# Full graph-attention layer kernel: pre-norm, projection, rank-one leaky-ReLU attention through two masked fp16 accumulations, final layer norm and residual, hand-synchronised over five engines

A Trainium2 kernel in raw Bass, reviewed for correctness before it was run.

## The reference

~~~python
import numpy as np
import jax
import jax.numpy as jnp
def _softmax(x, axis=-1):
    return jax.nn.softmax(x, axis=axis)
def _gelu(x):
    return jax.nn.gelu(x, approximate=True)
def _silu(x):
    return jax.nn.silu(x)
def _sigmoid(x):
    return jax.nn.sigmoid(x)
def _layernorm(x, axis=-1, eps=1e-05):
    m = jnp.mean(x, axis=axis, keepdims=True)
    v = jnp.var(x, axis=axis, keepdims=True)
    return (x - m) / jnp.sqrt(v + eps)
def _scatter_add(tgt, idx, src, axis=0):
    return tgt.at[idx].add(src)
def _segment_sum(src, seg, n):
    return jax.ops.segment_sum(src, seg, n)
kernel_name = 'mk_adj_preln_d1_adj_r2_0e4020'
def setup_inputs(seed: int=0):
    np.random.seed(seed)
    _w = jnp.asarray
    def _rec_inputs():
        import jax
        import jax.numpy as jnp
        _gk = jax.random.key(seed)
        x = -0.000929 + 1 * jax.random.normal(jax.random.fold_in(_gk, 1), (8192, 128), jnp.float32)
        _a = jax.random.bernoulli(jax.random.fold_in(_gk, 2), 0.000976562, (8192, 8192))
        _a = jnp.logical_or(_a, jnp.swapaxes(_a, -1, -2))
        _a = jnp.logical_or(_a, jnp.eye(8192, dtype=bool))
        _af = _a.astype(jnp.float32)
        adj = _af
        return (x, adj)
    x, adj = _rec_inputs()
    def _L0_gnn_setup():
        import jax, jax.numpy as jnp
        import numpy as np
        ALPHA = 0.2
        NEG_INF = -9000000000000000.0
        LN_EPS = 1e-05
        N = 2048
        IN_F = 128
        OUT_F = 128
        HEADS = 4
        HEAD_DIM = OUT_F // HEADS
        EDGE_PROB = 0.02
        key = jax.random.key(seed)
        kx, ka, kw, kav = jax.random.split(key, 4)
        x = jax.random.normal(kx, (N, IN_F), dtype=jnp.float32)
        adj = jax.random.bernoulli(ka, EDGE_PROB, (N, N)).astype(jnp.float32)
        adj = jnp.maximum(adj, jnp.eye(N, dtype=jnp.float32))
        def xavier(k, shape, gain=1.414):
            fan_in, fan_out = (shape[0], shape[1])
            bound = gain * np.sqrt(6.0 / (fan_in + fan_out))
            return jax.random.uniform(k, shape, jnp.float32, -bound, bound)
        W = xavier(kw, (IN_F, OUT_F))
        a = xavier(kav, (2 * HEAD_DIM, 1))
        gamma = jnp.ones((OUT_F,), dtype=jnp.float32)
        beta = jnp.zeros((OUT_F,), dtype=jnp.float32)
        return {'x': x, 'adj': adj, 'W': W, 'a': a, 'gamma': gamma, 'beta': beta}
    _L0_gnn_all = _L0_gnn_setup()
    _L0_gnn_in = {k: v for k, v in _L0_gnn_all.items() if k in ('W', 'a', 'gamma', 'beta')}
    del _L0_gnn_all
    return {'x': x, 'adj': adj, 'L0_gnn_W': _L0_gnn_in['W'], 'L0_gnn_a': _L0_gnn_in['a'], 'L0_gnn_gamma': _L0_gnn_in['gamma'], 'L0_gnn_beta': _L0_gnn_in['beta']}
def reference(x, adj, L0_gnn_W, L0_gnn_a, L0_gnn_gamma, L0_gnn_beta):
    import jax
    import jax.numpy as jnp
    def _L0_gnn_ref(x, adj, W, a, gamma, beta):
        import jax, jax.numpy as jnp
        import numpy as np
        ALPHA = 0.2
        NEG_INF = -9000000000000000.0
        LN_EPS = 1e-05
        N = 2048
        IN_F = 128
        OUT_F = 128
        HEADS = 4
        HEAD_DIM = OUT_F // HEADS
        EDGE_PROB = 0.02
        n = x.shape[0]
        head_dim = a.shape[0] // 2
        heads = W.shape[1] // head_dim
        h = (x @ W).reshape(n, heads, head_dim)
        src = jnp.einsum('nhd,d->nh', h, a[:head_dim, 0])
        dst = jnp.einsum('nhd,d->nh', h, a[head_dim:, 0])
        e = src[:, :, None] + dst.T[None, :, :]
        e = jnp.where(e > 0, e, ALPHA * e)
        mask = adj[:, None, :] > 0
        e = jnp.where(mask, e, NEG_INF)
        attn = jax.nn.softmax(e, axis=-1)
        out = jnp.einsum('nhm,mhd->nhd', attn, h)
        out = out.reshape(n, heads * head_dim)
        mu = jnp.mean(out, axis=-1, keepdims=True)
        var = jnp.var(out, axis=-1, keepdims=True)
        out = (out - mu) / jnp.sqrt(var + LN_EPS) * gamma + beta
        return out
    h = jnp.maximum(_layernorm(x, axis=-1), 0.0)
    x = x + _L0_gnn_ref(h, adj, L0_gnn_W, L0_gnn_a, L0_gnn_gamma, L0_gnn_beta)
    return x
_drawn_inputs = setup_inputs
def setup_inputs(seed=0):
    import zlib
    import numpy as np
    out = dict(_drawn_inputs(seed))
    spreads = {'L0_gnn_gamma': (1.0, 0.2), 'L0_gnn_beta': (0.0, 0.1)}
    factors = {}
    for name, (base, spread) in spreads.items():
        noise = np.random.default_rng([zlib.crc32(name.encode()), seed]).standard_normal(out[name].shape)
        drawn = base * np.exp(spread * noise) if base else spread * noise
        out[name] = jnp.asarray(drawn.astype(out[name].dtype))
    for name, factor in factors.items():
        out[name] = (out[name] * factor).astype(out[name].dtype)
    return out
~~~

## The kernel

A first version; none has passed the check yet.

The kernel normalises and projects all nodes, then splits exp(leaky(s+d)) into a part for positive edges and a part for negative edges, so attention becomes masked matmuls of 0/±1 masks with precomputed fp16 high and low weights. Adjacency tiles are loaded as fp32, turned on the tensor engine through their upper bf16 halves, and made into masks by the vector and scalar engines. Six PSUM banks hold the sums for 512 rows at a time. GpSimd finishes each block with the softmax division, layer norm and residual while the next block runs.

~~~python
import math
import concourse.bass as bass
from concourse import mybir
from contextlib import ExitStack
RMAX = bass.bass_isa.ReduceOp.max
def kernel_body(nc, x, adj, W, a, gamma, beta, out):
    fp32 = mybir.dt.float32
    bf16 = mybir.dt.bfloat16
    fp16 = mybir.dt.float16
    ALU = mybir.AluOpType
    ACT = mybir.ActivationFunctionType
    AX = mybir.AxisListType
    P = 128
    N, F = x.shape
    HD = a.shape[0] // 2
    H = W.shape[1] // HD
    HA = HD + 1
    NT = N // P
    EPS = 1e-5
    SLOPE = 0.2
    PG = 8
    PSTEPS = NT // PG
    IB = 4
    BI = IB * P
    BLOCKS = N // BI
    CJ = 2
    LJ = 4
    NBUF = 4
    CPL = LJ // CJ
    BODY = NBUF * CPL
    CHUNKS = NT // CJ
    BODIES = CHUNKS // BODY
    WC = 4 * HA
    SCALE = 10 * math.log(2.0)
    LO = 2048.0
    ZH = H - 1
    ctx = ExitStack()
    with ctx:
        def sb(name, shape, dt):
            return ctx.enter_context(nc.sbuf_tensor(name, shape, dt))
        def sem(name):
            return ctx.enter_context(nc.semaphore(name))
        weights = sb("weights", [P, NT, H, WC], fp16)
        adj_in = sb("adj_in", [P, NBUF, IB, LJ * P], fp32)
        maskA = sb("maskA", [P, 2, CJ, BI], fp16)
        maskB = sb("maskB", [P, 2, H, CJ, BI], fp16)
        below = sb("below", [P, 2, ZH, CJ, BI], bf16)
        s_rows = sb("s_rows", [P, 2, H, BI], fp32)
        hbig = sb("hbig", [P, NT * H * HA], fp32)
        haug = hbig[:, :].rearrange("p (t h c) -> p t h c", h=H, c=HA)
        sd = sb("sd", [P, 2 * H, NT], fp32)
        negd = sb("negd", [P, NT, H], fp32)
        coefU = sb("coefU", [P, NT, H], fp32)
        coefV = sb("coefV", [P, NT, H], fp32)
        expU = sb("expU", [P, NT, H], fp32)
        expV = sb("expV", [P, NT, H], fp32)
        ident = sb("ident", [P, P], fp32)
        ident16 = sb("ident16", [P, P], bf16)
        ones = sb("ones", [P, P], fp32)
        zero16 = sb("zero16", [1, 512], fp16)
        gam = sb("gam", [P, F], fp32)
        bet = sb("bet", [P, F], fp32)
        small = sb("small", [P, 64], fp32)
        hsum = sb("hsum", [P, H * HA], fp32)
        zf = below[:, :, :, :, :].bitcast(fp32).rearrange("p a b c d -> p (a b c d)")
        bf = maskB[:, :, :, :, :].bitcast(fp32).rearrange("p a b c d -> p (a b c d)")
        xin = bf[:, 0:2 * PG * F].rearrange("p (s t f) -> p s t f", s=2, f=F)
        hn = bf[:, 2 * PG * F:4 * PG * F].rearrange("p (s t f) -> p s t f", s=2, f=F)
        hnT = zf[:, 0:PG * P].rearrange("p (t n) -> p t n", n=P)
        o = PG * P
        Wsb = zf[:, o:o + F]
        WT = zf[:, o + F:o + 2 * F]
        WA = zf[:, o + 2 * F:o + 2 * F + 2 * H]
        Asd = zf[:, o + 2 * F + 2 * H:o + 2 * F + 4 * H]
        o += 2 * F + 4 * H
        stats = zf[:, o:o + PG * 6].rearrange("p (t c) -> p t c", c=6)
        mv = zf[:, o + PG * 6:o + PG * 10].rearrange("p (s t c) -> p s t c", s=2, c=2)
        o += PG * 10
        rstd = zf[:, o:o + 2 * PG].rearrange("p (s t) -> p s t", s=2)
        nmr = zf[:, o + 2 * PG:o + 4 * PG].rearrange("p (s t) -> p s t", s=2)
        vpe = zf[:, o + 4 * PG:o + 5 * PG]
        gate = sb("gate", [P, 1], fp32)
        epsc = sb("epsc", [P, PG], fp32)[:, :]
        inv_lo = sb("inv_lo", [P, 1], fp32)[:, :]
        expo = small[:, 48:56]
        mone = small[:, 32:48]
        o += 5 * PG
        assert o <= zf.shape[1]
        WG = 4
        WSTEPS = NT // WG
        XN = WG * H * HA
        xw = [bf[:, k * XN:(k + 1) * XN].rearrange("p (t h c) -> p t h c", h=H, c=HA) for k in range(2)]
        srow_st = bf[:, 2 * XN:2 * XN + 2 * P].rearrange("p (k n) -> p k n", n=P)
        o = 2 * XN + 2 * P
        yv = bf[:, o:o + 2 * NT * H].rearrange("p (k h t) -> p k h t", h=H, k=2)
        o += 2 * NT * H
        hpart = bf[:, o:o + H * HA]
        e = 0
        acc_sb = hbig[:, 0:IB * H * WC].rearrange("p (i h c) -> p i h c", h=H, c=WC)
        e += IB * H * WC
        uu = hbig[:, e:e + IB * H * HA].rearrange("p (i h c) -> p i h c", h=H, c=HA)
        e += IB * H * HA
        vv = hbig[:, e:e + IB * H * HA].rearrange("p (i h c) -> p i h c", h=H, c=HA)
        e += IB * H * HA
        feat = hbig[:, e:e + IB * F].rearrange("p (i f) -> p i f", f=F)
        e += IB * F
        tree = hbig[:, e:e + IB * F].rearrange("p (i f) -> p i f", f=F)
        e += IB * F
        x_res = hbig[:, e:e + 2 * IB * F].rearrange("p (s i f) -> p s i f", s=2, f=F)
        e += 2 * IB * F
        yout = hbig[:, e:e + IB * F].rearrange("p (i f) -> p i f", f=F)
        e += IB * F
        sq = hbig[:, e:e + IB * F].rearrange("p (i f) -> p i f", f=F)
        e += IB * F
        lnst = hbig[:, e:e + 8 * IB].rearrange("p (k i) -> p k i", i=IB)
        e += 8 * IB
        e0 = hbig[:, e:e + IB * H].rearrange("p (i h) -> p i h", h=H)
        e += IB * H
        assert e <= NT * H * HA
        bank = [ctx.enter_context(nc.psum_tensor(f"bank{i}", [P, 512], fp32)) for i in range(8)]
        ptr = [bank[0], bank[1]]
        ph = [bank[2], bank[3]]
        psd = bank[4]
        pmisc = bank[5]
        accA = [bank[i][:, 0:3 * WC].rearrange("p (h c) -> p h c", c=WC) for i in range(IB)]
        accB = [bank[4 + i][:, 0:2 * WC].rearrange("p (i c) -> p i c", c=WC) for i in range(IB // 2)]
        turned = [bank[6 + s][:, :].bitcast(bf16).rearrange("p (u i) -> p u i", i=BI) for s in range(2)]
        def acc(it, h):
            return accA[it][:, h, :] if h < 3 else accB[it // 2][:, it % 2, :]
        s_dram = nc.dram_tensor("s_scratch", [H, N], fp32, kind="Internal").ap()
        consts_loaded = sem("consts_loaded")
        a_loaded = sem("a_loaded")
        consts_made = sem("consts_made")
        asd_clear = sem("asd_clear")
        wt_turned = sem("wt_turned")
        wt_copied = sem("wt_copied")
        wa_made = sem("wa_made")
        wa_copied = sem("wa_copied")
        x_loaded = [sem(f"x_loaded{i}") for i in range(2)]
        stats_made = sem("stats_made")
        moments_made = sem("moments_made")
        norm_made = sem("norm_made")
        hn_made = sem("hn_made")
        hn_turned = sem("hn_turned")
        hnT_copied = sem("hnT_copied")
        h_made = sem("h_made")
        h_copied = sem("h_copied")
        s_turned = sem("s_turned")
        s_copied = sem("s_copied")
        s_stored = sem("s_stored")
        col_max = sem("col_max")
        all_max = sem("all_max")
        bias_made = sem("bias_made")
        exps_made = sem("exps_made")
        expU_negated = sem("expU_negated")
        y_made = sem("y_made")
        coefs_made = sem("coefs_made")
        scaled = sem("scaled")
        hi_made = sem("hi_made")
        rest_made = sem("rest_made")
        lo_made = sem("lo_made")
        hsum_part = sem("hsum_part")
        hsum_made = sem("hsum_made")
        hsum_copied = sem("hsum_copied")
        adj_loaded = [sem(f"adj_loaded{i}") for i in range(NBUF)]
        rows_loaded = [sem(f"rows_loaded{i}") for i in range(2)]
        tile_turned = sem("tile_turned")
        maskA_made = sem("maskA_made")
        below_made = sem("below_made")
        masks_made = sem("masks_made")
        masks_used = sem("masks_used")
        acc_copied = sem("acc_copied")
        acc_read = sem("acc_read")
        pool_step = sem("pool_step")
        y_stored = sem("y_stored")
        block = ctx.enter_context(nc.Block())
        @block.sync
        def _(sp):
            sp.dma_start(Wsb, W).then_inc(consts_loaded, 16)
            sp.dma_start(gam[:, :], gamma.partition_broadcast(P)).then_inc(consts_loaded, 16)
            sp.dma_start(bet[:, :], beta.partition_broadcast(P)).then_inc(consts_loaded, 16)
            x_v = x.rearrange("(t p) f -> p t f", p=P)
            with sp.Fori(0, PSTEPS // 2) as n:
                for s in range(2):
                    sp.wait_ge(hn_made, n * 2 + (s + 1))
                    sp.dma_start(xin[:, s], x_v[:, bass.ds(n * (2 * PG) + s * PG, PG), :]).then_inc(x_loaded[s], 16)
            sp.wait_ge(s_copied, 1)
            sp.dma_start(s_dram.rearrange("(k h) (t p) -> (h t) k p", p=P, k=2), srow_st).then_inc(s_stored, 16)
            sp.wait_ge(s_stored, 16)
            adj_v = adj.rearrange("(b i p) j -> b p i j", i=IB, p=P)
            xr_v = x.rearrange("(b i p) f -> b p i f", i=IB, p=P)
            def block_loads(b, half):
                sp.wait_ge(acc_read, b + 1)
                sp.dma_start(s_rows[:, half], s_dram[:, bass.ds(b * BI, BI)].partition_broadcast(P)).then_inc(rows_loaded[half], 16)
                sp.dma_start(x_res[:, half], xr_v[b]).then_inc(rows_loaded[half], 16)
                with sp.Fori(0, BODIES) as q:
                    for k in range(NBUF):
                        sp.wait_ge(tile_turned, (b * BODIES + q) * BODY + (k + 1) * CPL)
                        sp.dma_start(adj_in[:, k], adj_v[b][:, :, bass.ds(q * (NBUF * LJ * P) + k * LJ * P, LJ * P)]).then_inc(adj_loaded[k], 16)
            sp.wait_ge(hsum_copied, 1)
            with sp.Fori(0, BLOCKS // 2) as bp:
                for half in range(2):
                    block_loads(bp * 2 + half, half)
        @block.gpsimd
        def _(pool):
            def chain():
                count = [0]
                def step(ins):
                    count[0] += 1
                    ins.then_inc(pool_step, 1)
                    pool.wait_ge(pool_step, count[0])
                return step
            pool.sem_inc(norm_made, 1)
            nc.gpsimd.memset(Asd, 0.0).then_inc(asd_clear, 1)
            nc.gpsimd.memset(ones[:, :], 1.0)
            nc.gpsimd.memset(zero16[:, :], 0.0)
            nc.gpsimd.memset(expo, -0.5)
            nc.gpsimd.memset(mone, -1.0)
            nc.gpsimd.memset(epsc, EPS)
            nc.gpsimd.memset(inv_lo, 1.0 / LO)
            nc.gpsimd.memset(haug[:, :, :, HD:HA], 1.0)
            nc.gpsimd.memset(ident[:, :], 0.0).then_inc(pool_step, 1)
            pool.wait_ge(pool_step, 1)
            nc.gpsimd.affine_select(out=ident[:, :], in_=ident[:, :], compare_op=ALU.not_equal, fill=1.0,
                                    base=0, pattern=[[-1, P]], channel_multiplier=1).then_inc(pool_step, 1)
            pool.wait_ge(pool_step, 2)
            pool.sem_clear(pool_step)
            nc.gpsimd.tensor_copy(ident16[:, :], ident[:, :]).then_inc(consts_made, 1)
            pool.wait_ge(asd_clear, 1)
            a_v = a.rearrange("(k d) o -> k d o", k=2)
            for h in range(H):
                for k in range(2):
                    pool.dma_start(Asd[h * HD:(h + 1) * HD, k * H + h:k * H + h + 1], a_v[k]).then_inc(a_loaded, 16)
            with pool.Fori(0, PSTEPS // 2) as n:
                for s in range(2):
                    st = n * 2 + s
                    pool.wait_ge(moments_made, st + 1)
                    pool.wait_ge(hn_made, st + 1)
                    step = chain()
                    step(nc.gpsimd.tensor_tensor(vpe, mv[:, s, :, 1], epsc, ALU.add))
                    step(nc.gpsimd.tensor_tensor(rstd[:, s], vpe, expo, ALU.pow))
                    step(nc.gpsimd.tensor_tensor(nmr[:, s], mv[:, s, :, 0], rstd[:, s], ALU.mult))
                    pool.sem_clear(pool_step)
                    nc.gpsimd.tensor_scalar(nmr[:, s], nmr[:, s], -1.0, None, ALU.mult).then_inc(norm_made, 1)
            pool.wait_ge(col_max, 3)
            nc.gpsimd.partition_all_reduce(small[:, 16:16 + 2 * H + 1], small[:, 0:2 * H + 1], P, RMAX).then_inc(all_max, 1)
            pool.wait_ge(hsum_copied, 1)
            pool.wait_ge(coefs_made, 1)
            pool.wait_ge(consts_loaded, 48)
            pool.sem_inc(acc_read, 2)
            out_v = out.rearrange("(b i p) f -> b p i f", i=IB, p=P)
            hs_b = hsum[:, :].rearrange("p (h c) -> p h c", c=HA).unsqueeze(1).broadcast_to([P, IB, H, HA])
            def over(ap, n):
                return ap.unsqueeze(len(ap.shape)).broadcast_to(list(ap.shape) + [n])
            def tree_sum(src, dst, step):
                w = F // 2
                step(nc.gpsimd.tensor_tensor(tree[:, :, 0:w], src[:, :, 0:w], src[:, :, w:F], ALU.add))
                while w > 2:
                    w //= 2
                    step(nc.gpsimd.tensor_tensor(tree[:, :, 0:w], tree[:, :, 0:w], tree[:, :, w:2 * w], ALU.add))
                step(nc.gpsimd.tensor_tensor(dst, tree[:, :, 0], tree[:, :, 1], ALU.add))
            with pool.Fori(0, BLOCKS // 2) as bp:
                for half in range(2):
                    b = bp * 2 + half
                    pool.wait_ge(acc_copied, b * 2 + 4)
                    pool.wait_ge(rows_loaded[half], bp * 32 + 32)
                    cu = over(coefU[:, bass.ds(b * IB, IB), :], HA)
                    cv = over(coefV[:, bass.ds(b * IB, IB), :], HA)
                    def part(k):
                        return acc_sb[:, :, :, k * HA:(k + 1) * HA]
                    step = chain()
                    nc.gpsimd.tensor_tensor(uu, part(1), inv_lo.unsqueeze(2).unsqueeze(3).broadcast_to([P, IB, H, HA]), ALU.mult)
                    step(nc.gpsimd.tensor_scalar(vv, part(3), 1.0 / LO, None, ALU.mult))
                    nc.gpsimd.tensor_tensor(uu, uu, part(0), ALU.add)
                    step(nc.gpsimd.tensor_tensor(vv, vv, part(2), ALU.add))
                    nc.gpsimd.tensor_tensor(uu, uu, cu, ALU.mult)
                    step(nc.gpsimd.tensor_tensor(vv, vv, cv, ALU.mult))
                    step(nc.gpsimd.tensor_tensor(uu, uu, vv, ALU.add))
                    step(nc.gpsimd.tensor_scalar(e0, uu[:, :, :, HD], 0.0, None, ALU.is_equal))
                    step(nc.gpsimd.tensor_tensor(vv, hs_b, over(e0, HA), ALU.mult))
                    step(nc.gpsimd.tensor_tensor(uu, uu, vv, ALU.add))
                    step(nc.gpsimd.tensor_tensor(e0, uu[:, :, :, HD], mone.rearrange("p (i h) -> p i h", h=H), ALU.pow))
                    step(nc.gpsimd.tensor_tensor(feat.rearrange("p i (h c) -> p i h c", c=HD), uu[:, :, :, 0:HD],
                                                 over(e0, HD), ALU.mult))
                    tree_sum(feat, lnst[:, 0], step)
                    step(nc.gpsimd.tensor_scalar(lnst[:, 1], lnst[:, 0], 1.0 / F, None, ALU.mult))
                    step(nc.gpsimd.tensor_tensor(feat, feat, over(lnst[:, 1], F), ALU.subtract))
                    step(nc.gpsimd.tensor_tensor(sq, feat, feat, ALU.mult))
                    tree_sum(sq, lnst[:, 2], step)
                    step(nc.gpsimd.tensor_scalar(lnst[:, 3], lnst[:, 2], 1.0 / F, EPS, ALU.mult, ALU.add))
                    step(nc.gpsimd.tensor_tensor(lnst[:, 4], lnst[:, 3], expo[:, 0:IB], ALU.pow))
                    step(nc.gpsimd.tensor_tensor(feat, feat, over(lnst[:, 4], F), ALU.mult))
                    step(nc.gpsimd.tensor_tensor(feat, feat, gam[:, :].unsqueeze(1).broadcast_to([P, IB, F]), ALU.mult))
                    step(nc.gpsimd.tensor_tensor(feat, feat, bet[:, :].unsqueeze(1).broadcast_to([P, IB, F]), ALU.add))
                    pool.sem_clear(pool_step)
                    nc.gpsimd.tensor_tensor(yout, feat, x_res[:, half], ALU.add).then_inc(acc_read, 1)
                    pool.wait_ge(acc_read, b + 3)
                    pool.dma_start(out_v[b], yout).then_inc(y_stored, 16)
                    pool.wait_ge(y_stored, b * 16 + 16)
        @block.vector
        def _(dve):
            dve.sem_inc(lo_made, 2)
            dve.sem_inc(masks_made, 2)
            dve.sem_inc(maskA_made, 1)
            dve.wait_ge(wt_turned, 1)
            nc.vector.tensor_copy(WT, pmisc[:, 0:F]).then_inc(wt_copied, 1)
            dve.wait_ge(wa_made, 1)
            nc.vector.tensor_copy(WA, pmisc[:, F:F + 2 * H]).then_inc(wa_copied, 1)
            def layer_stats(st, s, loads):
                dve.wait_ge(x_loaded[s], loads)
                dve.wait_ge(moments_made, st)
                for t in range(PG):
                    last = nc.vector.bn_stats(stats[:, t], xin[:, s, t])
                last.then_inc(stats_made, 1)
                dve.wait_ge(stats_made, st + 1)
                if isinstance(st, int) and st == 0:
                    pass
                else:
                    dve.wait_ge(norm_made, st)
                nc.vector.memset(gate[:, :], 0.0)
                for t in range(PG):
                    last = nc.vector.bn_aggr(mv[:, s, t], stats[:, t])
                last.then_inc(moments_made, 1)
            def copy_turned(st):
                dve.wait_ge(hn_turned, st + 3)
                dve.wait_ge(h_made, st + 1)
                for i in range(2):
                    last = nc.vector.tensor_copy(hnT[:, 4 * i:4 * i + 4], ptr[i][:, :].rearrange("p (t n) -> p t n", n=P))
                last.then_inc(hnT_copied, 1)
            layer_stats(0, 0, 16)
            with dve.Fori(0, PSTEPS // 2 - 1) as n:
                layer_stats(n * 2 + 1, 1, n * 16 + 16)
                copy_turned(n * 2)
                layer_stats(n * 2 + 2, 0, n * 16 + 32)
                copy_turned(n * 2 + 1)
            layer_stats(PSTEPS - 1, 1, 8 * PSTEPS)
            copy_turned(PSTEPS - 2)
            copy_turned(PSTEPS - 1)
            dve.wait_ge(h_copied, PSTEPS + 1)
            nc.vector.tensor_reduce(small[:, 0:H], sd[:, H:2 * H, :], axis=AX.X, op=ALU.max).then_inc(col_max, 1)
            nc.vector.tensor_reduce(small[:, H:2 * H], sd[:, H:2 * H, :], axis=AX.X, op=ALU.min, negate=True).then_inc(col_max, 1)
            nc.vector.tensor_reduce(small[:, 2 * H:2 * H + 1], haug[:, :, :, 0:HD], axis=AX.XYZ, op=ALU.max,
                                    apply_absolute_value=True).then_inc(col_max, 1)
            dve.wait_ge(s_turned, 1)
            nc.vector.tensor_copy(srow_st, pmisc[:, 0:2 * P].rearrange("p (k n) -> p k n", n=P)).then_inc(s_copied, 1)
            nc.vector.tensor_scalar(negd[:, :, :].rearrange("p t h -> p h t"), sd[:, H:2 * H, :], -1.0, None, ALU.mult)
            dve.wait_ge(all_max, 1)
            nc.vector.tensor_scalar(small[:, 56:60], small[:, 16:16 + H], -1.0, SCALE, ALU.mult, ALU.add)
            nc.vector.tensor_scalar(small[:, 60:64], small[:, 16:16 + H], -SLOPE, SCALE, ALU.mult, ALU.add).then_inc(bias_made, 1)
            for h in range(H):
                nc.vector.tensor_scalar(yv[:, 0, h], sd[:, h, :], small[:, 16 + h:17 + h], 0.0, ALU.add, ALU.min)
                last = nc.vector.tensor_scalar(yv[:, 1, h], sd[:, h, :], small[:, 16 + h:17 + h], 0.0, ALU.add, ALU.max)
            last.then_inc(y_made, 1)
            dve.wait_ge(exps_made, 1)
            nc.vector.tensor_scalar(expU[:, :, :], expU[:, :, :], -1.0, None, ALU.mult).then_inc(expU_negated, 1)
            dve.wait_ge(expU_negated, 1)
            with dve.Fori(0, WSTEPS) as g:
                for k, ex in enumerate((expU, expV)):
                    dve.wait_ge(lo_made, g * 2 + (k + 1))
                    nc.vector.tensor_tensor(xw[k], haug[:, bass.ds(g * WG, WG)],
                                            ex[:, bass.ds(g * WG, WG), :].unsqueeze(3).broadcast_to([P, WG, H, HA]),
                                            ALU.mult).then_inc(scaled, 1)
                for k in range(2):
                    dve.wait_ge(hi_made, g * 2 + (k + 1))
                    nc.vector.tensor_tensor(xw[k], xw[k], weights[:, bass.ds(g * WG, WG), :, 2 * k * HA:(2 * k + 1) * HA],
                                            ALU.subtract).then_inc(rest_made, 1)
            nc.vector.tensor_reduce(hpart, hbig[:, :].rearrange("p (t c) -> p c t", t=NT), axis=AX.X, op=ALU.add).then_inc(hsum_part, 1)
            dve.wait_ge(hsum_made, 1)
            nc.vector.tensor_copy(hsum[:, :], pmisc[:, 0:H * HA]).then_inc(hsum_copied, 1)
            dve.wait_ge(lo_made, 2 * WSTEPS + 2)
            dve.wait_ge(coefs_made, 1)
            dve.wait_ge(s_stored, 16)
            def masks(c, slot, half, jt):
                dve.wait_ge(tile_turned, c + (2 * NBUF + 1))
                dve.wait_ge(masks_used, c + 1)
                nc.vector.tensor_scalar(maskA[:, slot], turned[slot], 0.0, -1.0, ALU.is_gt, ALU.mult).then_inc(maskA_made, 1)
                dve.wait_ge(maskA_made, c + 2)
                for u in range(CJ):
                    nc.vector.scalar_tensor_tensor(maskB[:, slot, 0, u], s_rows[:, half, 0], negd[:, bass.ds(jt + u, 1), 0],
                                                   maskA[:, slot, u], ALU.is_lt, ALU.logical_and)
                dve.wait_ge(below_made, c + 1)
                nc.vector.tensor_tensor(maskB[:, slot, H - ZH:H].rearrange("p h u i -> p h (u i)"),
                                        below[:, slot].rearrange("p h u i -> p h (u i)"),
                                        maskA[:, slot].rearrange("p u i -> p (u i)").unsqueeze(1).broadcast_to([P, ZH, CJ * BI]),
                                        ALU.logical_and).then_inc(masks_made, 1)
            def flush(b):
                dve.wait_ge(masks_used, b * CHUNKS + 2)
                dve.wait_ge(acc_read, b + 1)
                nc.vector.tensor_copy(acc_sb[:, 2, 0:3], accA[2])
                nc.vector.tensor_copy(acc_sb[:, 3, 0:3], accA[3])
                nc.vector.tensor_copy(acc_sb[:, 0:2, 3], accB[0]).then_inc(acc_copied, 1)
            with dve.Fori(0, BLOCKS // 2) as bp:
                for half in range(2):
                    b = bp * 2 + half
                    dve.wait_ge(rows_loaded[half], bp * 32 + 32)
                    for k in range(BODY):
                        masks(b * CHUNKS + k, k % 2, half, k * CJ)
                        if k == 0:
                            flush(b)
                    with dve.Fori(1, BODIES) as q:
                        for k in range(BODY):
                            masks((b * BODIES + q) * BODY + k, k % 2, half, q * (BODY * CJ) + k * CJ)
            flush(BLOCKS)
        @block.scalar
        def _(act):
            act.sem_inc(hn_made, 2)
            act.sem_inc(h_copied, 1)
            def normalise(st, s):
                act.wait_ge(norm_made, st + 2)
                act.wait_ge(hn_turned, st + 1)
                for t in range(PG):
                    last = nc.scalar.activation(hn[:, s, t], xin[:, s, t], ACT.Relu,
                                                bias=nmr[:, s, t:t + 1], scale=rstd[:, s, t:t + 1])
                last.then_inc(hn_made, 1)
            def copy_h(st, t0):
                act.wait_ge(h_made, st + 2)
                for i in range(2):
                    nc.scalar.activation(haug[:, bass.ds(t0 + 4 * i, 4), :, 0:HD],
                                         ph[i][:, :].rearrange("p (t h c) -> p t h c", h=H, c=HD), ACT.Copy)
                nc.scalar.activation(sd[:, :, bass.ds(t0, PG)],
                                     psd[:, 0:PG * 2 * H].rearrange("p (t c) -> p c t", c=2 * H), ACT.Copy).then_inc(h_copied, 1)
            act.wait_ge(consts_made, 1)
            normalise(0, 0)
            with act.Fori(0, PSTEPS // 2 - 1) as n:
                normalise(n * 2 + 1, 1)
                copy_h(n * 2, n * (2 * PG))
                normalise(n * 2 + 2, 0)
                copy_h(n * 2 + 1, n * (2 * PG) + PG)
            normalise(PSTEPS - 1, 1)
            copy_h(PSTEPS - 2, NT - 2 * PG)
            copy_h(PSTEPS - 1, NT - PG)
            act.wait_ge(bias_made, 1)
            for h in range(H):
                nc.scalar.activation(expU[:, :, h], sd[:, H + h, :], ACT.Exp, bias=small[:, 56 + h:57 + h])
                last = nc.scalar.activation(expV[:, :, h], sd[:, H + h, :], ACT.Exp, bias=small[:, 60 + h:61 + h], scale=SLOPE)
            last.then_inc(exps_made, 1)
            act.wait_ge(y_made, 1)
            nc.scalar.activation(coefU[:, :, :].rearrange("p t h -> p h t"), yv[:, 0], ACT.Exp, scale=1.0 - SLOPE)
            nc.scalar.activation(coefV[:, :, :].rearrange("p t h -> p h t"), yv[:, 1], ACT.Exp, scale=SLOPE - 1.0).then_inc(coefs_made, 1)
            with act.Fori(0, WSTEPS) as g:
                for k in range(2):
                    act.wait_ge(scaled, g * 2 + (k + 1))
                    nc.scalar.activation(weights[:, bass.ds(g * WG, WG), :, 2 * k * HA:(2 * k + 1) * HA], xw[k],
                                         ACT.Copy).then_inc(hi_made, 1)
                for k in range(2):
                    act.wait_ge(rest_made, g * 2 + (k + 1))
                    nc.scalar.activation(weights[:, bass.ds(g * WG, WG), :, (2 * k + 1) * HA:(2 * k + 2) * HA], xw[k],
                                         ACT.Copy, scale=LO).then_inc(lo_made, 1)
            def compare(c, slot, half, jt):
                act.wait_ge(masks_made, c + 1)
                for u in range(CJ):
                    for z in range(ZH):
                        h = H - ZH + z
                        last = nc.scalar.activation(below[:, slot, z, u], s_rows[:, half, h], ACT.Relu,
                                                    bias=negd[:, bass.ds(jt + u, 1), h], scale=-1.0)
                last.then_inc(below_made, 1)
            def flush(b):
                act.wait_ge(masks_used, b * CHUNKS + 2)
                act.wait_ge(acc_read, b + 1)
                nc.scalar.activation(acc_sb[:, 0, 0:3], accA[0], ACT.Copy)
                nc.scalar.activation(acc_sb[:, 1, 0:3], accA[1], ACT.Copy)
                nc.scalar.activation(acc_sb[:, 2:4, 3], accB[1], ACT.Copy).then_inc(acc_copied, 1)
            act.wait_ge(hsum_copied, 1)
            with act.Fori(0, BLOCKS // 2) as bp:
                for half in range(2):
                    b = bp * 2 + half
                    act.wait_ge(rows_loaded[half], bp * 32 + 32)
                    for k in range(BODY):
                        compare(b * CHUNKS + k, k % 2, half, k * CJ)
                        if k == 1:
                            flush(b)
                    with act.Fori(1, BODIES) as q:
                        for k in range(BODY):
                            compare((b * BODIES + q) * BODY + k, k % 2, half, q * (BODY * CJ) + k * CJ)
            flush(BLOCKS)
        @block.tensor
        def _(pe):
            pe.sem_inc(hn_turned, 2)
            pe.sem_inc(h_made, 1)
            pe.sem_inc(tile_turned, 2 * NBUF)
            pe.wait_ge(consts_made, 1)
            pe.wait_ge(consts_loaded, 48)
            nc.tensor.transpose(pmisc[:, 0:F], Wsb, ident[:, :]).then_inc(wt_turned, 1)
            pe.wait_ge(wt_copied, 1)
            pe.wait_ge(a_loaded, 16 * 2 * H)
            nc.tensor.matmul(pmisc[:, F:F + 2 * H], WT, Asd, start=True, stop=True).then_inc(wa_made, 1)
            pe.wait_ge(wa_copied, 1)
            def turn_rows(st, s):
                pe.wait_ge(hn_made, st + 3)
                pe.wait_ge(hnT_copied, st)
                for t in range(PG):
                    last = nc.tensor.transpose(ptr[t // 4][:, (t % 4) * P:(t % 4 + 1) * P], hn[:, s, t], ident[:, :])
                last.then_inc(hn_turned, 1)
            def project(st):
                pe.wait_ge(hnT_copied, st + 1)
                pe.wait_ge(h_copied, st + 1)
                for t in range(PG):
                    nc.tensor.matmul(ph[t // 4][:, (t % 4) * F:(t % 4 + 1) * F], hnT[:, t], Wsb, start=True, stop=True)
                    last = nc.tensor.matmul(psd[:, t * 2 * H:(t + 1) * 2 * H], hnT[:, t], WA, start=True, stop=True)
                last.then_inc(h_made, 1)
            turn_rows(0, 0)
            with pe.Fori(0, PSTEPS // 2 - 1) as n:
                turn_rows(n * 2 + 1, 1)
                project(n * 2)
                turn_rows(n * 2 + 2, 0)
                project(n * 2 + 1)
            turn_rows(PSTEPS - 1, 1)
            project(PSTEPS - 2)
            project(PSTEPS - 1)
            pe.wait_ge(h_copied, PSTEPS + 1)
            for k in range(2):
                last = nc.tensor.transpose(pmisc[:, k * P:(k + 1) * P], sd[:, 2 * k:2 * k + 2, :].rearrange("p h t -> p (h t)"), ident[:, :])
            last.then_inc(s_turned, 1)
            pe.wait_ge(hsum_part, 1)
            pe.wait_ge(s_copied, 1)
            nc.tensor.matmul(pmisc[:, 0:H * HA], ones[:, :], hpart, start=True, stop=True).then_inc(hsum_made, 1)
            pe.wait_ge(hsum_copied, 1)
            def turn(slot, k, cc):
                a16 = adj_in[:, k].bitcast(bf16)
                for u in range(CJ):
                    for it in range(IB):
                        j0 = 2 * (cc * CJ + u) * P
                        last = nc.tensor.transpose(turned[slot][:, u, it * P:(it + 1) * P],
                                                   a16[:, it, j0 + 1:j0 + 2 * P:2], ident16[:, :])
                last.then_inc(tile_turned, 1)
            def clear():
                for i in range(6):
                    last = nc.tensor.matmul(bank[i][:, :], zero16[0:1, 0:P], zero16[0:1, :], start=True, stop=False,
                                            skip_group_check=True)
                return last
            def products(c, slot, jt):
                pe.wait_ge(masks_made, c + 3)
                for u in range(CJ):
                    w = weights[:, bass.ds(jt + u, 1)].squeeze(1)
                    for it in range(IB):
                        cols = slice(it * P, (it + 1) * P)
                        mA = maskA[:, slot, u, cols]
                        nc.tensor.matmul(accA[it][:, :, 0:2 * HA], mA, w[:, 0:3, 0:2 * HA], start=False, stop=False,
                                         skip_group_check=True)
                        nc.tensor.matmul(accB[it // 2][:, it % 2, 0:2 * HA], mA, w[:, 3, 0:2 * HA], start=False, stop=False,
                                         skip_group_check=True)
                        for h in range(H):
                            last = nc.tensor.matmul(acc(it, h), maskB[:, slot, h, u, cols], w[:, h], start=False, stop=False,
                                                    skip_group_check=True)
                last.then_inc(masks_used, 1)
            def chunk(b, q, k, turn_next=True):
                c = (b * BODIES + q) * BODY + k
                if turn_next:
                    m = (k + 1) % BODY
                    if m % CPL == 0:
                        pe.wait_ge(adj_loaded[m // CPL], (b * BODIES + q) * 16 + (16 if m else 32))
                    pe.wait_ge(maskA_made, c + 1)
                    turn(m % 2, m // CPL, m % CPL)
                products(c, k % 2, q * (BODY * CJ) + k * CJ)
            def attend(b, bodies):
                pe.wait_ge(acc_copied, b * 2 + 2)
                clear()
                with pe.Fori(0, bodies) as q:
                    for k in range(BODY):
                        chunk(b, q, k)
            clear().then_inc(masks_used, 2)
            pe.wait_ge(adj_loaded[0], 16)
            turn(0, 0, 0)
            with pe.Fori(0, BLOCKS - 1) as b:
                attend(b, BODIES)
            attend(BLOCKS - 1, BODIES - 1)
            for k in range(BODY):
                chunk(BLOCKS - 1, BODIES - 1, k, turn_next=k < BODY - 1)
_INS = ["x", "adj", "L0_gnn_W", "L0_gnn_a", "L0_gnn_gamma", "L0_gnn_beta"]
def kernel(**inputs):
    import numpy as _np
    import concourse.bacc as _bacc
    from concourse import mybir as _mybir
    from concourse.bass_utils import run_bass_kernel_spmd as _run
    nc = _bacc.Bacc("TRN2", target_bir_lowering=False, num_devices=1)
    arrays, args = {}, []
    for name in _INS:
        arr = _np.ascontiguousarray(inputs[name])
        arrays[f"in_{name}_dram"] = arr
        args.append(nc.dram_tensor(f"in_{name}_dram", arr.shape, _mybir.dt.from_np(arr.dtype), kind="ExternalInput").ap())
    o = nc.dram_tensor("out_0_dram", arrays["in_x_dram"].shape, _mybir.dt.float32, kind="ExternalOutput").ap()
    kernel_body(nc, *args, o)
    r = _run(nc, [arrays], core_ids=[0])
    return r.results[0]["out_0_dram"]
~~~

## The check

The check is the build for the chip, then a run in the instruction-level simulator with its race detector on. The run must end, and the outputs must be finite and agree with the reference within bounds. The ways it can end:

A. it passes
B. a data race: two accesses to the same memory (SBUF, PSUM or DRAM) that nothing orders, a PSUM bank conflict among them
C. a semaphore race: a wait that different increments can meet, or an increment or clear that is not ordered with a wait and can change what the wait sees
D. deadlock or hang: instructions wait on each other for ever, whether the build finds the cycle, the simulator stops, or the run times out
E. NaN or inf turns up in an output or on the way
F. wrong values: finite, but they differ from the reference by more than the check allows
G. a read of memory that was never written or still holds another tile's data, or an access out of bounds
H. the build refuses the kernel: no space, an operand or instruction that the hardware rules do not allow, or a check of the builder such as low-precision accumulation
I. the chip stops the program with an error

## The review, before the run

Sizes: N=8192, NT=64, BLOCKS=16, CHUNKS=32 of CJ=2 tiles, BODY=8, BODIES=4.

**Space and aliases.** The SBUF tensors total about 190 KiB per partition, which fits. The `bf` view holds 4096 floats, filled exactly by `xin` and `hn`. `zf` uses 1416 of 3072. The late `hbig` layout ends at 6288 of 8448. Safe.
- `srow_st`, `yv`, `xw` and `hpart` overwrite `xin` only after `h_copied` reaches 9.
- Masks overwrite them after `lo_made` 34, `coefs_made`, `s_stored` and `hsum_made`.
- `acc_sb` and `x_res` overwrite `haug` only after `pool.sem_inc(acc_read, 2)`, which follows `hsum_copied`.

**Projection phase.** With their seeds, `hn_made`, `norm_made` and `hn_turned` end step st at st+3, st+2 and st+3. `h_made` and `h_copied` both end it at st+2. Each wait matches a reuse distance of one or two steps. The tail (`turn_rows(7)`, `project(6)`, `project(7)`) closes without a cycle. The last `x_loaded` wait is 64, which is four loads. Safe.

**Main loop.**
- `tile_turned` is c+9 after the turn of chunk c, which `masks` awaits. The reload of `adj_in[k]` for body B waits for 8B+2k+2, the value after the previous body's second turn of that buffer.
- `turned[slot]` is rewritten after `maskA_made` c+1, which is mask c-1.
- `maskA` and `maskB` wait for `masks_used` c+1, which is products c-2.
- `below` waits for `masks_made` c+1, which is masks c-2.
- `adj_loaded` waits are 16B+16, or 16B+32 when the next body starts. Both match.

**Flush.** `flush(b)` waits for `masks_used` 32b+2, the last product of block b-1. PE waits for `acc_copied` 2b+2 before `clear()`. DVE and ACT both increment `acc_copied`, but neither can reach flush b+1 before both have done flush b, so no wait can be met by the wrong pair. DVE reads banks 2, 3 and 4; ACT reads 0, 1 and 5. GpSimd's last wait is 34, which is 17 flushes. `s_rows` and `x_res` are reloaded after `acc_read` b+1, when block b-2 is finished.

**GpSimd chain.** Each `sem_clear(pool_step)` follows a wait for every counted increment. The unstepped `uu` operations precede a stepped `vv` operation on the same in-order engine.

**PSUM.** `clear()` writes all 512 columns of six banks with `start=True`, setting the written bits, and later products use `start=False`. Per the Trainium skill's PSUM page, that makes them accumulate. The 396 and 264 columns used fit one bank. The adjacency transposes write bf16 from bf16.

**Algebra and numerics.** The U weights are negated. A -1 mask therefore adds every edge, and the 0/1 `maskB` removes the negative ones while adding V. `coefU` and `coefV` match normalisation by s+dmax. With scale 1024, fp16 has ample room, and the low part is scaled by 2048. Self loops keep the denominator positive. No read precedes its write.

**Least trusted place.** `nc.vector.tensor_scalar(maskA[:, slot], turned[slot], 0.0, -1.0, ALU.is_gt, ALU.mult)` turns a non-edge into 0.0 × -1.0 = -0.0. That value goes into `ALU.logical_and` for `maskB`. The Trainium skill's page on DVE scalar operands and state says logical operations judge the bit pattern, so -0.0 counts as true and should not be fed to them.

Under that rule `maskB` would ignore adjacency. Every pair with s+d<0 would add V and subtract U, which is finite but grossly wrong. Under ordinary numeric truthiness -0.0 is false and the masks are exact. The matmul with `maskA` is harmless either way. The outcome depends on how the simulator evaluates the operation, and numeric evaluation seems likelier.

Smaller doubts are `then_inc(masks_used, 2)` on a matmul and register-offset scalar pointers such as `negd[:, bass.ds(jt + u, 1), h]`, which the build might refuse.

Chances: A 57, B 7, C 4, D 3, E 2, F 17, G 2, H 7, I 1.

Forecast: A

## The result

The version gave wrong values.

~~~text
output 0 (8192, 128): relative error 3.886e-01 (under 2e-2 is asked for); farthest at (5855, 25): 0.6717361807823181 for -4.787585735321045
~~~

## The repair

A later version passed the same check. Against the failing version:

~~~diff
--- before.py
+++ after.py
@@ -373,7 +373,7 @@
             def masks(c, slot, half, jt):
                 dve.wait_ge(tile_turned, c + (2 * NBUF + 1))
                 dve.wait_ge(masks_used, c + 1)
-                nc.vector.tensor_scalar(maskA[:, slot], turned[slot], 0.0, -1.0, ALU.is_gt, ALU.mult).then_inc(maskA_made, 1)
+                nc.vector.tensor_scalar(maskA[:, slot], turned[slot], 0.0, 1.0, ALU.is_le, ALU.subtract).then_inc(maskA_made, 1)
                 dve.wait_ge(maskA_made, c + 2)
                 for u in range(CJ):
                     nc.vector.scalar_tensor_tensor(maskB[:, slot, 0, u], s_rows[:, half, 0], negd[:, bass.ds(jt + u, 1), 0],
~~~

## Why

**The lines.** The mask of edges is made by

`nc.vector.tensor_scalar(maskA[:, slot], turned[slot], 0.0, -1.0, ALU.is_gt, ALU.mult).then_inc(maskA_made, 1)`

For an edge this gives 1.0 × -1.0 = -1.0. For a non-edge it gives 0.0 × -1.0 = -0.0, stored in `maskA` as an fp16 zero with its sign bit set.

`maskA` is then an operand of two logical operations. Head 0 uses `scalar_tensor_tensor` with `ALU.is_lt, ALU.logical_and`. The other three heads use the `tensor_tensor` of `below` and `maskA` with `ALU.logical_and`. The Trainium skill's page on DVE scalar operands and state says that logical ops judge truth by the bit pattern, so -0.0 is true. A non-edge therefore passes the test exactly as an edge does, and `maskB` is 1 wherever s+d < 0, whatever the adjacency says.

**The arithmetic.** Write z for s+d. `maskA` adds U over edges, because `expU` is negated and the mask is -1. `maskB` is meant to take U away and add V on negative edges only. With the fault it does so on every negative pair.

After `coefU` and `coefV`, V − U stands for e^(0.2z) − e^z, up to a factor common to the row and head. So each non-edge with z < 0 enters the sums with that weight. The weight is positive and peaks at about 0.535 near z = -2.

A row has about 17 true neighbours: 8191 × 0.00195 ≈ 16, and itself. It has more than 8000 non-neighbours, any of which counts when z < 0. The attention is then spread over strangers.

The spurious weights are positive, so they cannot drive the denominator to zero or below. The output stays finite and reaches the comparison, which reports

`output 0 (8192, 128): relative error 3.886e-01 (under 2e-2 is asked for)`

Pairs with z ≥ 0 are untouched: there the compare or `below` is itself zero. The `maskA` matmuls are also unharmed, since -0.0 times a finite weight adds nothing.

**The repair.** It is one line: `0.0, 1.0, ALU.is_le, ALU.subtract`. An edge gives 0 − 1.0 = -1.0 as before. A non-edge gives 1.0 − 1.0 = +0.0, whose bits are all zero, so `logical_and` is false.

The only change in `maskA` for this 0/1 adjacency is the sign of zero. That the later version passes therefore singles out this sign as the cause. It is a cure and not a way round the check: `maskB` again equals edge and s+d < 0. The repair touches no semaphore, buffer, weight or logical operation.

**Not settled.** No dump of `maskA` or `maskB` is shown, so -0.0 in memory is inferred. The size 0.3886 and the row and column named as farthest are not derived here. They depend on the share of negative pairs per head and row, and on the checker's measure. No run shows whether head 0 and the other heads failed alike; both use the same operation on the same mask.

## On a chip

It would do the same harm on a chip: silent, finite, wrong attention with no error. This rests on the Trainium skill's page on DVE scalar operands and state, which says for trn2 that logical ops treat -0.0 as true; no chip run is shown.

## The review in hindsight

The review named the cause and chose another letter. It worked out that a non-edge becomes `0.0 × -1.0 = -0.0`, cited the rule that logical operations take -0.0 as true, and described the result: "`maskB` would ignore adjacency", finite and grossly wrong.

The step that went wrong is the next one: "The outcome depends on how the simulator evaluates the operation, and numeric evaluation seems likelier." Nothing supported that preference. The only evidence at hand was a plain statement about the operation, with -0.0 as its own example, and the kernel's line produces that very value for every non-edge. F received 17 and A received 57.

Under that rule the code left no way out before any run; the code alone does not show that the simulator follows the rule. Both consumers of `maskA` on the vector engine use `ALU.logical_and`, and nothing between the multiply and them could turn -0.0 into +0.0. The fp16 store keeps the sign.

The other suspicions the review left open, the increment of 2 on a matmul and the register-offset scalar pointers, are unchanged in the version that passed.

## What to carry to other kernels

When a mask feeds a logical operation, follow the sign of its zeros, not only their value. A false comparison result (0.0) times a negative constant gives -0.0, which the DVE's logical ops take as true. Form the negative mask so that false comes out as +0.0, as `is_le` followed by subtracting 1.0 does, or give the logical operation the raw comparison result. A matmul on the same mask cannot reveal the fault, because there -0.0 is an ordinary zero.
